# A change to a kernel

A Trainium2 kernel in raw Bass. Each change is traced through the code before it is run; then its result is given, and at the end why.

## The inputs

From the reference program:

~~~python
kernel_name = 'mk_xattn_ffn_d1_seqx_r8_f685d3'
~~~

The reference program's inputs, by name, type and shape:

~~~text
x: float32 [4, 256, 256]
ctx_512: float32 [4, 256, 64]
L0_xattn_Wq: float32 [64, 64]
L0_xattn_Wk: float32 [64, 64]
L0_xattn_gamma_raw: float32 []
L0_ffn_gate_w: float32 [8, 256]
L0_ffn_w1: float32 [8, 128, 256]
L0_ffn_w2: float32 [8, 256, 128]
L0_ffn_w3: float32 [8, 128, 256]
L0_ffn_ws1: float32 [128, 256]
L0_ffn_ws2: float32 [256, 128]
L0_ffn_ws3: float32 [128, 256]
~~~

## The kernel

This version passes the check below. Parts that the changes do not touch are left out, as marked.

~~~python
import concourse.bass as bass
from concourse import mybir
from contextlib import ExitStack
F32 = mybir.dt.float32
F32R = mybir.dt.float32r
ALU = mybir.AluOpType
ACT = mybir.ActivationFunctionType
P = 128
B = 4
N = 256
D = 256
DC = 64
HEADS = 4
T = N // P
KD = D // P
E = 8
INTER = 128
TOPK = int(N * 0.3)
SIM_SCALE = 1.0 / (float(DC // HEADS) ** 0.5 * HEADS)
# ... lines 20 to 30 stand in the diff
            return es.enter_context(nc.sbuf_tensor(name, shape, dt))
        def pb(name):
            return es.enter_context(nc.psum_tensor(name, [P, 512], F32))
        def sem(name):
            return es.enter_context(nc.semaphore(name))
        x_sb = sb("x_sb", [P, B, T, D])
        ctx_sb = sb("ctx_sb", [DC, B * N])
        wqk_sb = sb("wqk_sb", [DC, 2, DC])
        gamma_sb = sb("gamma_sb", [P, 1])
        gate_sb = sb("gate_sb", [P, KD, E])
        gate_r = sb("gate_r", [P, KD, 2, E], F32R)
        up_raw = sb("up_raw", [P, 1 + E, 2, KD, INTER])
        up_hi = sb("up_hi", [P, 1 + E, 2, KD, INTER], F32R)
        up_lo = sb("up_lo", [P, 1 + E, 2, KD, INTER], F32R)
        dn_raw = sb("dn_raw", [P, 1 + E, D])
        dn_hi = sb("dn_hi", [P, 1 + E, D], F32R)
        dn_lo = sb("dn_lo", [P, 1 + E, D], F32R)
        ident = sb("ident", [P, P])
# ... lines 49 to 54 stand in the diff
        g_quarter = sb("g_quarter", [P, 1])
        qkT = sb("qkT", [DC, 2, N])
# ... lines 57 to 62 stand in the diff
        mv1 = sb("mv1", [P, T, 2])
        var1 = sb("var1", [P, T])
        rs1 = sb("rs1", [P, T])
# ... lines 66 to 69 left out
        ln1 = sb("ln1", [P, T, N])
        base = sb("base", [P, T, N])
# ... lines 72 to 74 left out
        var2 = sb("var2", [P, T])
        rs2 = sb("rs2", [P, T])
        z = sb("z", [P, T, D])
# ... lines 78 to 83 stand in the diff
        rest = sb("rest", [P, T, E + FILL])
        lgd = sb("lgd", [P, T, E])
        ex = sb("ex", [P, T, E])
        exs = sb("exs", [P, T])
        exr = sb("exr", [P, T])
        chosen = sb("chosen", [P, T, E])
        exc = sb("exc", [P, T, E])
        comb = sb("comb", [P, T, E])
        comb_r = sb("comb_r", [P, T, 2, E], F32R)
        combT = sb("combT", [2 * E, N], F32R)
# ... lines 94 to 98 left out
        fin = [sb(f"fin{b}", [P, T, D]) for b in range(B)]
        ps_a = pb("ps_a")
        ps_b = pb("ps_b")
        ps_h = [pb("ps_h0"), pb("ps_h1")]
# ... lines 103 to 108 stand in the diff
        gate_in = sem("gate_in")
        w_in = [sem(f"w_in{s}") for s in range(SLOTS)]
        pool_self = sem("pool_self")
        act_self = sem("act_self")
# ... lines 113 to 124 stand in the diff
        sim_ready = sem("sim_ready")
# ... lines 126 to 131 stand in the diff
        maskT_ready = sem("maskT_ready")
        x1_ready = sem("x1_ready")
        stats2_ready = sem("stats2_ready")
# ... lines 135 to 144 left out
        combT_copied = sem("combT_copied")
# ... lines 146 to 153 left out
        down_done = sem("down_done")
        fin_ready = sem("fin_ready")
        out_done = sem("out_done")
# ... lines 157 to 168 stand in the diff
            for s in range(1, SLOTS):
                e = 2 * s - 2
# ... lines 171 to 176 stand in the diff
                sp.wait_ge(fin_ready, b + 1)
                sp.dma_start(out[b].rearrange("(t p) d -> p t d", p=P), fin[b][:, :, :]).then_inc(out_done, 16)
            sp.wait_ge(out_done, 16 * B)
        @block.gpsimd
        def _(pool):
            done = [0]
            def link(ins):
                done[0] += 1
# ... lines 185 to 192 stand in the diff
                pool.wait_ge(w_hi, 2 * s + 2)
                nc.gpsimd.tensor_tensor(dn_lo[:, a:z_], dn_raw[:, a:z_], dn_hi[:, a:z_].bitcast(F32),
                                        ALU.subtract).then_inc(w_lo, 1)
            def norm1(b):
                pool.wait_ge(stats1_ready, b + 1)
                link(nc.gpsimd.tensor_scalar(var1[:, :], mv1[:, :, 1], 1e-5, None, ALU.add))
                link(nc.gpsimd.tensor_tensor(rs1[:, :], var1[:, :], minus_half[:, :], ALU.pow))
                if b == 0:
                    pool.wait_ge(gamma_ready, 1)
                link(nc.gpsimd.tensor_scalar(c1[:, :], rs1[:, :], g_rest[:, 0:1], None, ALU.mult))
                nc.gpsimd.tensor_scalar(sc1[:, :], c1[:, :], 1.0, None, ALU.add)
                link(nc.gpsimd.tensor_tensor(mc1[:, :], mv1[:, :, 0], c1[:, :], ALU.mult))
                link(nc.gpsimd.tensor_scalar(bi1[:, :], mc1[:, :], -1.0, None, ALU.mult))
                for t in range(T):
# ... lines 207 to 212 stand in the diff
                                        ALU.mult, ALU.add).then_inc(sig_ready, 1)
            def add_masked(b):
                pool.wait_ge(masked_ready, T * (b + 1))
                nc.gpsimd.tensor_tensor(base[:, :, :], ln1[:, :, :], masked[:, :, :],
                                        ALU.add).then_inc(base_ready, 1)
            def norm2(b):
                pool.wait_ge(stats2_ready, b + 1)
                link(nc.gpsimd.tensor_scalar(var2[:, :], mv2[:, :, 1], 1e-5, None, ALU.add))
                nc.gpsimd.tensor_tensor(rs2[:, :], var2[:, :], minus_half[:, :], ALU.pow).then_inc(rs2_ready, 1)
            def exps(b):
                pool.wait_ge(lgd_ready, b + 1)
                nc.gpsimd.tensor_tensor(ex[:, :, :], euler[:, :, :], lgd[:, :, :], ALU.pow).then_inc(exp_ready, 1)
            def low_g(b, s):
                i = SLOTS * b + s
                w = N * len(experts_of(s))
# ... lines 228 to 272 stand in the diff
                act.wait_ge(w_in[s], 48)
                nc.scalar.activation(up_hi[:, a:z_], up_raw[:, a:z_], ACT.Copy).then_inc(w_hi, 1)
# ... lines 275 to 288 stand in the diff
                if b >= 2:
# ... lines 290 to 295 stand in the diff
                    act.wait_ge(spread_ready, 4 * b)
                nc.scalar.activation(combT[:, :], ps_a[0:2 * E, 0:N], ACT.Copy).then_inc(combT_copied, 1)
            def silu(b, s):
                i = SLOTS * b + s
                w = N * len(experts_of(s))
                act.wait_ge(h_ready, i + 1)
                if i >= 2:
                    act.wait_ge(prod_ready, i - 1)
                nc.scalar.activation(sil[i % 2][:, :w], ps_h[i % 2][:, :w], ACT.Silu).then_inc(silu_ready, 1)
            def high_g(b, s):
                i = SLOTS * b + s
                w = N * len(experts_of(s))
                if s == 0:
                    act.wait_ge(prod_ready, i + 1)
                else:
                    act.wait_ge(gc_ready, 4 * b + s)
                if i >= 3:
                    act.wait_ge(down_done, i - 2)
                nc.scalar.activation(g_hi[i % 3][:, :w], gc[i % 2][:, :w], ACT.Copy).then_inc(ghi_ready, 1)
            copy_qk(0)
# ... lines 316 to 341 stand in the diff
            def link(ins):
                done[0] += 1
                ins.then_inc(dve_self, 1)
                dve.wait_ge(dve_self, done[0])
            def stats(src, st, mv, ready):
                for t in range(T):
                    last = nc.vector.bn_stats(st[:, t, :], src[:, t, :])
                link(last)
                for t in range(T):
                    last = nc.vector.bn_aggr(mv[:, t, :], st[:, t, :])
                last.then_inc(ready, 1)
            def norm1(b):
                dve.wait_ge(x_in[b], 16)
# ... lines 355 to 384 stand in the diff
                if b >= 2:
                    dve.wait_ge(fin_ready, b - 1)
                nc.vector.tensor_tensor(x1[b % 2][:, :, :], base[:, :, :],
                                        ps_a[:, :].rearrange("p (t n) -> p t n", t=T), ALU.add).then_inc(x1_ready, 1)
                dve.wait_ge(x1_ready, b + 1)
                stats(x1[b % 2], st2, mv2, stats2_ready)
            def norm2(b):
                dve.wait_ge(rs2_ready, b + 1)
                dve.wait_ge(stats2_ready, b + 1)
                for t in range(T):
                    nc.vector.tensor_scalar(z[:, t, :], x1[b % 2][:, t, :], mv2[:, t, 0:1], rs2[:, t:t + 1],
                                            ALU.subtract, ALU.mult).then_inc(z_ready, 1)
            def low_z(b):
                dve.wait_ge(zhi_ready, b + 1)
                nc.vector.tensor_tensor(z_lo[b % 2][:, :, :], ps_b[:, :].rearrange("p (k n) -> p k n", k=KD),
                                        z_hi[b % 2][:, :, :].bitcast(F32), ALU.subtract).then_inc(zlo_ready, 1)
            def route_a(b):
                dve.wait_ge(logits_ready, b + 1)
                link(nc.vector.tensor_copy(lgp[:, :, :, :],
                                           ps_a[:, 0:T * 2 * E].rearrange("p (t a e) -> p t a e", t=T, a=2)))
                link(nc.vector.tensor_tensor(lgx[:, :, 0:E], lgp[:, :, 0, :], lgp[:, :, 1, :], ALU.add))
                for t in range(T):
                    last = nc.vector.max(lg8[:, t, :], lgx[:, t, 0:E])
                link(last)
                nc.vector.tensor_copy(take[:, :, 0:2], lg8[:, :, 0:2]).then_inc(dve_self, 1)
# ... lines 410 to 412 left out
                nc.vector.tensor_tensor(lgd[:, :, :], lgx[:, :, 0:E], lg8[:, :, 0:1].broadcast_to([P, T, E]),
                                        ALU.subtract).then_inc(lgd_ready, 1)
                dve.wait_ge(dve_self, done[0])
                for t in range(T):
                    last = nc.vector.match_replace(out=rest[:, t, :], in_to_replace=take[:, t, :],
                                                   in_values=lgx[:, t, :], imm_value=LOWEST)
                link(last)
                link(nc.vector.tensor_tensor(chosen[:, :, :], lgx[:, :, 0:E], rest[:, :, 0:E], ALU.not_equal))
            def route_b(b):
                dve.wait_ge(exp_ready, b + 1)
                nc.vector.tensor_reduce(exs[:, :], ex[:, :, :], axis=mybir.AxisListType.X, op=ALU.add)\
                    .then_inc(dve_self, 1)
                done[0] += 1
                nc.vector.tensor_tensor(exc[:, :, :], ex[:, :, :], chosen[:, :, :], ALU.mult)
                dve.wait_ge(dve_self, done[0])
                link(nc.vector.reciprocal(exr[:, :], exs[:, :]))
                link(nc.vector.tensor_tensor(comb[:, :, :], exc[:, :, :],
                                             exr[:, :].unsqueeze(2).broadcast_to([P, T, E]), ALU.mult))
                link(nc.vector.tensor_copy(comb_r[:, :, 0, :], comb[:, :, :]))
                nc.vector.tensor_tensor(comb_r[:, :, 1, :], comb[:, :, :], comb_r[:, :, 0, :].bitcast(F32),
                                        ALU.subtract).then_inc(comb_ready, 1)
            def gate_values(b, s):
                i = SLOTS * b + s
                w = N * len(experts_of(s))
                dve.wait_ge(silu_ready, i + 1)
                dve.wait_ge(u_ready, i + 1)
                if i >= 2:
                    dve.wait_ge(glo_ready, i - 1)
                if s == 0:
                    nc.vector.tensor_tensor(gc[i % 2][:, :w], sil[i % 2][:, :w], ps_u[i % 2][:, :w],
                                            ALU.mult).then_inc(prod_ready, 1)
                else:
                    nc.vector.tensor_tensor(prod[:, :w], sil[i % 2][:, :w], ps_u[i % 2][:, :w],
                                            ALU.mult).then_inc(prod_ready, 1)
                    dve.wait_ge(prod_ready, i + 1)
                    dve.wait_ge(spread_ready, 4 * b + s)
                    nc.vector.tensor_tensor(gc[i % 2][:, :w], prod[:, :w], ps_c[:, :w],
                                            ALU.mult).then_inc(gc_ready, 1)
            def residual2(b):
                dve.wait_ge(down_done, SLOTS * (b + 1))
# ... lines 453 to 464 stand in the diff
            residual1(0)
            norm2(0)
            low_z(0)
            dve.wait_ge(consts_ready, 1)
# ... lines 469 to 519 stand in the diff
                        last = nc.tensor.transpose(ps_a[:, j * N + t * P:j * N + (t + 1) * P],
                                                   masked[:, t, j * P:(j + 1) * P], ident[:, :])
                last.then_inc(maskT_ready, 1)
            def transpose_z(b):
                pe.wait_ge(tanh_ready, b + 1)
                for t in range(T):
                    pe.wait_ge(z_ready, T * b + t + 1)
                    for k in range(KD):
                        last = nc.tensor.transpose(ps_b[:, k * N + t * P:k * N + (t + 1) * P],
                                                   z[:, t, k * P:(k + 1) * P], ident[:, :])
                last.then_inc(zT_ready, 1)
            def logits(b):
                pe.wait_ge(zhi_ready, b + 1)
                if b == 0:
# ... lines 534 to 548 stand in the diff
                for t in range(T):
                    last = nc.tensor.transpose(ps_a[0:2 * E, t * P:(t + 1) * P],
                                               comb_r[:, t, :, :].rearrange("p a e -> p (a e)").bitcast(F32),
                                               ident[:, :])
                last.then_inc(combT_ready, 1)
            def up(b, s):
# ... lines 555 to 561 stand in the diff
                for a, (bank, ready) in enumerate(((ps_h, h_ready), (ps_u, u_ready))):
                    for n, e in enumerate(experts_of(s)):
                        dst = bank[i % 2][:, n * N:(n + 1) * N]
                        m = 0
                        for w, zz in ((up_hi, z_hi), (up_lo, z_hi), (up_hi, z_lo)):
                            for k in range(KD):
                                last = nc.tensor.matmul(dst, w[:, e, a, k, :], zz[b % 2][:, k, :],
                                                        start=(m == 0), stop=(m == 3 * KD - 1))
                                m += 1
                    last.then_inc(ready, 1)
            def spread(b, s):
# ... lines 573 to 579 stand in the diff
                    last = nc.tensor.matmul(ps_c[:, n * N:(n + 1) * N], pick_r[:, 2 * s - 2 + n, :], combT[:, :],
                                            start=True, stop=True)
                last.then_inc(spread_ready, 1)
            def down(b, s):
                i = SLOTS * b + s
                if s == 0 and b >= 1:
                    pe.wait_ge(fin_ready, b)
                pe.wait_ge(ghi_ready, i + 1)
                pe.wait_ge(glo_ready, i + 1)
                for n, e in enumerate(experts_of(s)):
                    for t in range(T):
                        tok = slice(n * N + t * P, n * N + (t + 1) * P)
                        for m, (g, w) in enumerate(((g_hi, dn_hi), (g_hi, dn_lo), (g_lo, dn_hi))):
                            last = nc.tensor.matmul(ps_y[:, t * D:(t + 1) * D], g[i % 3][:, tok], w[:, e, :],
                                                    start=(s == 0 and t == 0 and m == 0),
                                                    stop=(s == SLOTS - 1 and n == 1 and m == 2),
                                                    skip_group_check=True)
# ... lines 597 to 626 stand in the diff
    from concourse.bass_utils import run_bass_kernel_spmd
    f = {k: np.asarray(v) for k, v in inputs.items()}
    def up_layout(w):
        e = w.shape[0]
        return w.transpose(2, 0, 1).reshape(KD, P, e, INTER).transpose(1, 2, 0, 3)
# ... lines 632 to 639 stand in the diff
        "w3t": up_layout(f["L0_ffn_w3"]),
        "w2t": f["L0_ffn_w2"].transpose(2, 0, 1),
        "ws1t": up_layout(f["L0_ffn_ws1"][None])[:, 0],
        "ws3t": up_layout(f["L0_ffn_ws3"][None])[:, 0],
        "ws2t": f["L0_ffn_ws2"].T,
    }
    arrays = {f"in_{k}": np.ascontiguousarray(v) for k, v in arrays.items()}
# ... lines 647 to 649 left out
    args.append(nc.dram_tensor("out_x", (B, N, D), F32, kind="ExternalOutput").ap())
    attention_ffn(nc, *args)
    r = run_bass_kernel_spmd(nc, [arrays], core_ids=[0])
    return r.results[0]["out_x"]
~~~

## The check

Each version is built for the chip and then run in the instruction-level simulator with its race detector on. The run must end, and the outputs must be finite and agree with the reference within bounds. A version can fail by a data race, a semaphore race, a deadlock, NaN or inf, wrong values, a read of memory that it has not written, or a refusal by the build. The simulator fills memory that was never written with NaN and refuses most reads of bytes that still belong to an earlier tile.

## Change 1, to the kernel above

~~~diff
--- before.py
+++ after.py
@@ -20,11 +20,15 @@
 LOWEST = -3.0e38
 ROUNDS = (TOPK + 7) // 8
 KTH = (TOPK - 1) % 8
+WINDOW = 16
+AIM = TOPK - WINDOW // 2 - 1
+FIRST_PIVOT = 0.6
+DENSITY = 105.0
 FILL = 6
 SLOTS = 1 + E // 2
 def experts_of(slot):
     return [0] if slot == 0 else [2 * slot - 1, 2 * slot]
-def attention_ffn(nc, x, ctxT, wqT, wkT, gamma, gateT, w1t, w3t, w2t, ws1t, ws3t, ws2t, out):
+def attention_ffn(nc, x, ctxT, wqkT, gamma, gateT, w1t, w3t, w2t, ws1t, ws3t, ws2t, out):
     es = ExitStack()
     with es:
         def sb(name, shape, dt=F32):
@@ -49,6 +53,9 @@
         pick = sb("pick", [2 * E, E, P])
         pick_r = sb("pick_r", [2 * E, E, P], F32R)
         minus_half = sb("minus_half", [P, T])
+        plus_half = sb("plus_half", [P, T])
+        ones = sb("ones", [P, 1])
+        above = sb("above", [P, T, WINDOW])
         euler = sb("euler", [P, T, E])
         g_tanh = sb("g_tanh", [P, 1])
         g_rest = sb("g_rest", [P, 1])
@@ -57,6 +64,20 @@
         scores = sb("scores", [P, T, N])
         left = sb("left", [P, T, N])
         top8 = sb("top8", [P, T, 8])
+        st0 = sb("st0", [P, T, 6])
+        mv0 = sb("mv0", [P, T, 2])
+        dev = sb("dev", [P, T])
+        step = sb("step", [P, T])
+        pivot = [sb(f"pivot{i}", [P, T]) for i in range(3)]
+        delta = sb("delta", [P, T])
+        count = sb("count", [P, T])
+        over = sb("over", [P, T, N])
+        near = sb("near", [P, T, WINDOW])
+        place = sb("place", [P, T, WINDOW])
+        hit = sb("hit", [P, 1])
+        hits = sb("hits", [1, 1], mybir.dt.int32)
+        kth_pick = sb("kth_pick", [P, T, WINDOW])
+        kth = sb("kth", [P, T])
         sig = sb("sig", [P, T, N])
         masked = sb("masked", [P, T, N])
         st1 = sb("st1", [P, T, 6])
@@ -78,6 +99,7 @@
         z_hi = [sb(f"z_hi{i}", [P, KD, N], F32R) for i in range(2)]
         z_lo = [sb(f"z_lo{i}", [P, KD, N], F32R) for i in range(2)]
         lgx = sb("lgx", [P, T, E + FILL])
+        lgT = sb("lgT", [2 * E, N])
         lgp = sb("lgp", [P, T, 2, E])
         lg8 = sb("lg8", [P, T, 8])
         take = sb("take", [P, T, 8])
@@ -103,6 +125,7 @@
         ps_u = [pb("ps_u0"), pb("ps_u1")]
         ps_c = pb("ps_c")
         ps_y = pb("ps_y")
+        ctx0_in = sem("ctx0_in")
         ctx_in = sem("ctx_in")
         x_in = [sem(f"x_in{b}") for b in range(B)]
         gamma_in = sem("gamma_in")
@@ -113,12 +136,15 @@
         dve_self = sem("dve_self")
         ident_ready = sem("ident_ready")
         pick_ready = sem("pick_ready")
+        pick_rounded = sem("pick_rounded")
         consts_ready = sem("consts_ready")
+        above_ready = sem("above_ready")
         gamma_tanh = sem("gamma_tanh")
         gamma_ready = sem("gamma_ready")
         gate_hi = sem("gate_hi")
         gate_ready = sem("gate_ready")
         w_hi = sem("w_hi")
+        w_lo0 = sem("w_lo0")
         w_lo = sem("w_lo")
         qk_ready = sem("qk_ready")
         qk_copied = sem("qk_copied")
@@ -126,6 +152,14 @@
         sim_copied = sem("sim_copied")
         tanh_ready = sem("tanh_ready")
         sig_ready = sem("sig_ready")
+        stats0_ready = sem("stats0_ready")
+        step_ready = sem("step_ready")
+        pivot_ready = sem("pivot_ready")
+        hit_ready = sem("hit_ready")
+        hits_ready = sem("hits_ready")
+        fallback = [sem(f"fallback{b}") for b in range(B)]
+        lgT_ready = sem("lgT_ready")
+        lgT_copied = sem("lgT_copied")
         stats1_ready = sem("stats1_ready")
         base_ready = sem("base_ready")
         masked_ready = sem("masked_ready")
@@ -157,12 +191,9 @@
         block = es.enter_context(nc.Block())
         @block.sync
         def _(sp):
-            sp.dma_start(ctx_sb[:, :], ctxT).then_inc(ctx_in, 16)
-            sp.dma_start(wqk_sb[:, 0, :], wqT).then_inc(ctx_in, 16)
-            sp.dma_start(wqk_sb[:, 1, :], wkT).then_inc(ctx_in, 16)
+            sp.dma_start(wqk_sb[:, :, :], wqkT).then_inc(ctx0_in, 16)
+            sp.dma_start(ctx_sb[:, 0:N], ctxT[:, 0:N]).then_inc(ctx0_in, 16)
             sp.dma_start(x_sb[:, 0, :, :], x[0].rearrange("(t p) d -> p t d", p=P)).then_inc(x_in[0], 16)
-            sp.dma_start(gamma_sb[:, :], gamma.partition_broadcast(P)).then_inc(gamma_in, 16)
-            sp.dma_start(gate_sb[:, :, :], gateT).then_inc(gate_in, 16)
             sp.dma_start(up_raw[:, 0, 0, :, :], ws1t).then_inc(w_in[0], 16)
             sp.dma_start(up_raw[:, 0, 1, :, :], ws3t).then_inc(w_in[0], 16)
             sp.dma_start(dn_raw[:, 0, :], ws2t).then_inc(w_in[0], 16)
@@ -171,6 +202,8 @@
                 sp.dma_start(up_raw[:, 1 + e:3 + e, 0, :, :], w1t[:, e:e + 2, :, :]).then_inc(w_in[s], 16)
                 sp.dma_start(up_raw[:, 1 + e:3 + e, 1, :, :], w3t[:, e:e + 2, :, :]).then_inc(w_in[s], 16)
                 sp.dma_start(dn_raw[:, 1 + e:3 + e, :], w2t[:, e:e + 2, :]).then_inc(w_in[s], 16)
+                if s == 1:
+                    sp.dma_start(ctx_sb[:, N:], ctxT[:, N:]).then_inc(ctx_in, 16)
             for b in range(1, B):
                 sp.dma_start(x_sb[:, b, :, :], x[b].rearrange("(t p) d -> p t d", p=P)).then_inc(x_in[b], 16)
             for b in range(B):
@@ -185,8 +218,7 @@
                 ins.then_inc(pool_self, 1)
                 pool.wait_ge(pool_self, done[0])
             def lower_parts(s):
-                ps = experts_of(s)
-                a, z_ = ps[0], ps[-1] + 1
+                a, z_ = 2 * s - 1, 2 * s + 1
                 pool.wait_ge(w_hi, 2 * s + 1)
                 nc.gpsimd.tensor_tensor(up_lo[:, a:z_], up_raw[:, a:z_], up_hi[:, a:z_].bitcast(F32),
                                         ALU.subtract).then_inc(w_lo, 1)
@@ -207,6 +239,10 @@
                     last = nc.gpsimd.tensor_scalar(ln1[:, t, :], x_sb[:, b, t, :], sc1[:, t:t + 1],
                                                    bi1[:, t:t + 1], ALU.mult, ALU.add)
                 link(last)
+            def deviation(b):
+                pool.wait_ge(stats0_ready, b + 1)
+                link(nc.gpsimd.tensor_tensor(dev[:, :], mv0[:, :, 1], plus_half[:, :], ALU.pow))
+                nc.gpsimd.tensor_scalar(step[:, :], dev[:, :], 1.0 / DENSITY, None, ALU.mult).then_inc(step_ready, 1)
             def sigmoid(b):
                 pool.wait_ge(tanh_ready, b + 1)
                 nc.gpsimd.tensor_scalar(sig[:, :, :], sig[:, :, :], g_quarter[:, 0:1], g_quarter[:, 0:1],
@@ -228,45 +264,61 @@
                 pool.wait_ge(ghi_ready, i + 1)
                 nc.gpsimd.tensor_tensor(g_lo[i % 3][:, :w], gc[i % 2][:, :w], g_hi[i % 3][:, :w].bitcast(F32),
                                         ALU.subtract).then_inc(glo_ready, 1)
+            nc.gpsimd.memset(plus_half[:, :], 0.5)
+            nc.gpsimd.memset(minus_half[:, :], -0.5)
             nc.gpsimd.memset(ident[:, :], 0.0).then_inc(ident_ready, 1)
             pool.wait_ge(ident_ready, 1)
             nc.gpsimd.affine_select(out=ident[:, :], in_=ident[:, :], compare_op=ALU.not_equal, fill=1.0, base=0,
                                     pattern=[[-1, P]], channel_multiplier=1).then_inc(ident_ready, 1)
-            nc.gpsimd.memset(minus_half[:, :], -0.5)
+            nc.gpsimd.memset(ones[:, :], 1.0)
+            nc.gpsimd.iota(above[:, :, :], pattern=[[0, T], [-1, WINDOW]], base=TOPK - 1, channel_multiplier=0,
+                           allow_small_or_imprecise_dtypes=True).then_inc(above_ready, 1)
             nc.gpsimd.memset(euler[:, :, :], 2.718281828459045)
             nc.gpsimd.memset(lgx[:, :, :], LOWEST)
             nc.gpsimd.memset(take[:, :, :], LOWEST).then_inc(consts_ready, 1)
-            pool.wait_ge(consts_ready, 1)
+            deviation(0)
+            norm1(0)
+            sigmoid(0)
+            lower_parts(1)
             link(nc.gpsimd.memset(pick[:, :, :], 0.0))
             for half in range(2):
-                link(nc.gpsimd.affine_select(out=pick[:, :, :], in_=pick[:, :, :], compare_op=ALU.not_equal, fill=1.0,
-                                             base=-E * half, pattern=[[-1, E], [0, P]], channel_multiplier=1))
-            nc.gpsimd.tensor_copy(pick_r[:, :, :], pick[:, :, :]).then_inc(pick_ready, 1)
-            norm1(0)
-            lower_parts(0)
-            sigmoid(0)
-            for s in range(1, SLOTS):
-                lower_parts(s)
+                last = nc.gpsimd.affine_select(out=pick[:, :, :], in_=pick[:, :, :], compare_op=ALU.not_equal,
+                                               fill=1.0, base=-E * half, pattern=[[-1, E], [0, P]],
+                                               channel_multiplier=1)
+                if half == 0:
+                    link(last)
+            last.then_inc(pick_ready, 1)
+            lower_parts(2)
             add_masked(0)
             norm2(0)
+            lower_parts(3)
             exps(0)
+            lower_parts(4)
             for b in range(B):
                 low_g(b, 0)
+                if b == 0:
+                    sigmoid(1)
+                    deviation(1)
                 if b + 1 < B:
                     norm1(b + 1)
                 low_g(b, 1)
-                if b + 1 < B:
-                    sigmoid(b + 1)
                 low_g(b, 2)
+                if b + 1 < B:
+                    add_masked(b + 1)
                 low_g(b, 3)
+                if b + 1 < B:
+                    norm2(b + 1)
                 low_g(b, 4)
                 if b + 1 < B:
-                    add_masked(b + 1)
-                    norm2(b + 1)
                     exps(b + 1)
+                if b + 2 < B:
+                    sigmoid(b + 2)
+                    deviation(b + 2)
         @block.scalar
         def _(act):
             nc.scalar.preload_act_table(ACT.Silu)
+            act.dma_start(gamma_sb[:, :], gamma.partition_broadcast(P)).then_inc(gamma_in, 16)
+            act.dma_start(gate_sb[:, :, :], gateT).then_inc(gate_in, 16)
             def upper_parts(s):
                 ps = experts_of(s)
                 a, z_ = ps[0], ps[-1] + 1
@@ -275,14 +327,16 @@
                 nc.scalar.activation(dn_hi[:, a:z_], dn_raw[:, a:z_], ACT.Copy).then_inc(w_hi, 1)
             def copy_qk(b):
                 act.wait_ge(qk_ready, b + 1)
-                nc.scalar.activation(qkT[:, :, :], ps_b[0:DC, :].rearrange("p (a n) -> p a n", a=2),
-                                     ACT.Copy).then_inc(qk_copied, 1)
+                for a in range(2):
+                    nc.scalar.activation(qkT[:, a, :], ps_b[a * DC:(a + 1) * DC, 0:N], ACT.Copy)\
+                        .then_inc(qk_copied, 1)
             def copy_scores(b):
-                act.wait_ge(sim_ready, b + 1)
                 v = ps_b[:, :].rearrange("p (t n) -> p t n", t=T)
                 if b >= 1:
                     act.wait_ge(masked_ready, T * b)
-                nc.scalar.activation(scores[:, :, :], v, ACT.Copy).then_inc(sim_copied, 1)
+                for t in range(T):
+                    act.wait_ge(sim_ready, T * b + t + 1)
+                    nc.scalar.activation(scores[:, t, :], v[:, t, :], ACT.Copy).then_inc(sim_copied, 1)
                 nc.scalar.activation(sig[:, :, :], v, ACT.Tanh, scale=SIM_SCALE / 2).then_inc(tanh_ready, 1)
             def high_z(b):
                 act.wait_ge(zT_ready, b + 1)
@@ -290,6 +344,9 @@
                     act.wait_ge(u_ready, SLOTS * (b - 1))
                 nc.scalar.activation(z_hi[b % 2][:, :, :], ps_b[:, :].rearrange("p (k n) -> p k n", k=KD),
                                      ACT.Copy).then_inc(zhi_ready, 1)
+            def copy_logits(b):
+                act.wait_ge(lgT_ready, b + 1)
+                nc.scalar.activation(lgT[:, :], ps_a[0:2 * E, 0:N], ACT.Copy).then_inc(lgT_copied, 1)
             def copy_combT(b):
                 act.wait_ge(combT_ready, b + 1)
                 if b >= 1:
@@ -316,26 +373,36 @@
             copy_scores(0)
             act.wait_ge(gamma_in, 16)
             nc.scalar.activation(g_tanh[:, :], gamma_sb[:, :], ACT.Tanh, scale=0.5).then_inc(gamma_tanh, 1)
+            for s in range(SLOTS):
+                upper_parts(s)
             act.wait_ge(gate_in, 16)
             nc.scalar.activation(gate_r[:, :, 0, :], gate_sb[:, :, :], ACT.Copy).then_inc(gate_hi, 1)
-            for s in range(SLOTS):
-                upper_parts(s)
+            act.wait_ge(pick_ready, 1)
+            nc.scalar.activation(pick_r[:, :, :], pick[:, :, :], ACT.Copy).then_inc(pick_rounded, 1)
             high_z(0)
+            copy_logits(0)
+            copy_qk(1)
             for b in range(B):
                 silu(b, 0)
                 high_g(b, 0)
-                if b + 1 < B:
-                    copy_qk(b + 1)
+                if b == 0:
+                    copy_scores(1)
                 silu(b, 1)
-                if b + 1 < B:
-                    copy_scores(b + 1)
                 copy_combT(b)
                 high_g(b, 1)
-                for s in range(2, SLOTS):
-                    silu(b, s)
-                    high_g(b, s)
+                silu(b, 2)
+                high_g(b, 2)
+                silu(b, 3)
+                high_g(b, 3)
                 if b + 1 < B:
                     high_z(b + 1)
+                silu(b, 4)
+                if b + 1 < B:
+                    copy_logits(b + 1)
+                high_g(b, 4)
+                if b + 2 < B:
+                    copy_qk(b + 2)
+                    copy_scores(b + 2)
         @block.vector
         def _(dve):
             done = [0]
@@ -355,30 +422,91 @@
                 if b >= 1:
                     dve.wait_ge(base_ready, b)
                 stats(x_sb[:, b], st1, mv1, stats1_ready)
-            def topk(b, first, last_):
-                if first == 0:
-                    dve.wait_ge(sim_copied, b + 1)
-                for r in range(first, last_):
-                    for t in range(T):
+            def above_pivot(b, n):
+                for t in range(T):
+                    last = nc.vector.tensor_scalar(over[:, t, :], scores[:, t, :], pivot[n][:, t:t + 1], 0.0,
+                                                   ALU.is_gt, ALU.add, accum_out=count[:, t:t + 1])
+                return last
+            def score_stats(b):
+                for t in range(T):
+                    dve.wait_ge(sim_copied, T * b + t + 1)
+                    last = nc.vector.bn_stats(st0[:, t, :], scores[:, t, :])
+                link(last)
+                for t in range(T):
+                    last = nc.vector.bn_aggr(mv0[:, t, :], st0[:, t, :])
+                last.then_inc(stats0_ready, 1)
+            def find_pivot(b):
+                dve.wait_ge(stats0_ready, b + 1)
+                dve.wait_ge(step_ready, b + 1)
+                link(nc.vector.scalar_tensor_tensor(pivot[0][:, :], dev[:, :], FIRST_PIVOT, mv0[:, :, 0],
+                                                    ALU.mult, ALU.add))
+                for n in range(2):
+                    link(above_pivot(b, n))
+                    link(nc.vector.scalar_tensor_tensor(delta[:, :], count[:, :], float(AIM), step[:, :],
+                                                        ALU.subtract, ALU.mult))
+                    link(nc.vector.tensor_tensor(pivot[n + 1][:, :], pivot[n][:, :], delta[:, :], ALU.add))
+            def drop_above(b):
+                link(above_pivot(b, 2))
+                link(nc.vector.scalar_tensor_tensor(left[:, :, :], over[:, :, :], LOWEST, scores[:, :, :],
+                                                    ALU.mult, ALU.add))
+            def take_near(b):
+                for t in range(T):
+                    nc.vector.max(near[:, t, 0:8], left[:, t, :]).then_inc(dve_self, 1)
+                    done[0] += 1
+                for t in range(T):
+                    dve.wait_ge(dve_self, done[0] - 1)
+                    nc.vector.match_replace(out=left[:, t, :], in_to_replace=near[:, t, 0:8],
+                                            in_values=left[:, t, :], imm_value=LOWEST).then_inc(dve_self, 1)
+                    done[0] += 1
+                for t in range(T):
+                    dve.wait_ge(dve_self, done[0] - 1 + t)
+                    last = nc.vector.max(near[:, t, 8:16], left[:, t, :])
+                dve.wait_ge(above_ready, 1)
+                link(nc.vector.tensor_tensor(place[:, :, :], above[:, :, :],
+                                             count[:, :].unsqueeze(2).broadcast_to([P, T, WINDOW]), ALU.is_equal))
+                if b >= 1:
+                    dve.wait_ge(hits_ready, b)
+                nc.vector.tensor_reduce(hit[:, :], place[:, :, :], axis=mybir.AxisListType.XY, op=ALU.add)\
+                    .then_inc(hit_ready, 1)
+                last = nc.vector.tensor_tensor(kth_pick[:, :, :], near[:, :, :], place[:, :, :], ALU.mult)
+                link(last)
+                link(nc.vector.tensor_reduce(kth[:, :], kth_pick[:, :, :], axis=mybir.AxisListType.X, op=ALU.add))
+            def check_hits(b):
+                dve.wait_ge(hits_ready, b + 1)
+                link(nc.vector.tensor_copy(hits[:, :], ps_a[0:1, 0:1]))
+                all_hits = dve.value_load(hits[0:1, 0:1], min_val=0, max_val=N)
+                with dve.If(all_hits < N):
+                    n = 0
+                    for r in range(ROUNDS):
                         src = scores if r == 0 else left
-                        if r > 0:
-                            dve.wait_ge(dve_self, done[0] - T + 1)
-                        nc.vector.max(top8[:, t, :], src[:, t, :]).then_inc(dve_self, 1)
-                        done[0] += 1
-                    if r == ROUNDS - 1:
-                        break
-                    for t in range(T):
-                        src = scores if r == 0 else left
-                        dve.wait_ge(dve_self, done[0] - T + 1)
-                        nc.vector.match_replace(out=left[:, t, :], in_to_replace=top8[:, t, :],
-                                                in_values=src[:, t, :], imm_value=LOWEST).then_inc(dve_self, 1)
-                        done[0] += 1
+                        for t in range(T):
+                            if r > 0:
+                                dve.wait_ge(fallback[b], n - 1)
+                            nc.vector.max(top8[:, t, :], src[:, t, :]).then_inc(fallback[b], 1)
+                            n += 1
+                        if r == ROUNDS - 1:
+                            break
+                        for t in range(T):
+                            dve.wait_ge(fallback[b], n - 1)
+                            nc.vector.match_replace(out=left[:, t, :], in_to_replace=top8[:, t, :],
+                                                    in_values=src[:, t, :], imm_value=LOWEST)\
+                                .then_inc(fallback[b], 1)
+                            n += 1
+                    dve.wait_ge(fallback[b], n)
+                    nc.vector.tensor_copy(kth[:, :], top8[:, :, KTH]).then_inc(fallback[b], 1)
+                    dve.wait_ge(fallback[b], n + 1)
             def mask(b):
                 dve.wait_ge(sig_ready, b + 1)
-                dve.wait_ge(dve_self, done[0])
-                for t in range(T):
-                    nc.vector.scalar_tensor_tensor(masked[:, t, :], scores[:, t, :], top8[:, t, KTH:KTH + 1],
+                for t in range(T):
+                    nc.vector.scalar_tensor_tensor(masked[:, t, :], scores[:, t, :], kth[:, t:t + 1],
                                                    sig[:, t, :], ALU.is_ge, ALU.mult).then_inc(masked_ready, 1)
+            def lower_parts0():
+                dve.wait_ge(w_hi, 1)
+                nc.vector.tensor_tensor(up_lo[:, 0], up_raw[:, 0], up_hi[:, 0].bitcast(F32),
+                                        ALU.subtract).then_inc(w_lo0, 1)
+                dve.wait_ge(w_hi, 2)
+                nc.vector.tensor_tensor(dn_lo[:, 0], dn_raw[:, 0], dn_hi[:, 0].bitcast(F32),
+                                        ALU.subtract).then_inc(w_lo0, 1)
             def residual1(b):
                 dve.wait_ge(maskT_ready, b + 1)
                 dve.wait_ge(base_ready, b + 1)
@@ -453,12 +581,17 @@
                 nc.vector.tensor_tensor(fin[b][:, :, :], x1[b % 2][:, :, :],
                                         ps_y[:, :].rearrange("p (t d) -> p t d", t=T), ALU.add).then_inc(fin_ready, 1)
             norm1(0)
+            score_stats(0)
             dve.wait_ge(gamma_tanh, 1)
             nc.vector.tensor_scalar(g_rest[:, :], g_tanh[:, :], -0.5, 0.5, ALU.mult, ALU.add)
             nc.vector.tensor_scalar(g_quarter[:, :], g_tanh[:, :], 0.125, 0.125, ALU.mult, ALU.add)\
                 .then_inc(gamma_ready, 1)
-            topk(0, 0, ROUNDS)
+            find_pivot(0)
+            drop_above(0)
+            take_near(0)
+            check_hits(0)
             mask(0)
+            lower_parts0()
             dve.wait_ge(gate_hi, 1)
             nc.vector.tensor_tensor(gate_r[:, :, 1, :], gate_sb[:, :, :], gate_r[:, :, 0, :].bitcast(F32),
                                     ALU.subtract).then_inc(gate_ready, 1)
@@ -469,51 +602,62 @@
             route_a(0)
             for b in range(B):
                 gate_values(b, 0)
-                route_b(b)
+                if b == 0:
+                    route_b(0)
+                    score_stats(1)
                 if b + 1 < B:
                     norm1(b + 1)
+                if b == 0:
+                    find_pivot(1)
+                if b >= 1:
+                    residual2(b - 1)
+                if b + 1 < B:
+                    drop_above(b + 1)
                 gate_values(b, 1)
                 if b + 1 < B:
-                    topk(b + 1, 0, 3)
+                    take_near(b + 1)
                 gate_values(b, 2)
                 if b + 1 < B:
-                    topk(b + 1, 3, 6)
+                    check_hits(b + 1)
+                    mask(b + 1)
                 gate_values(b, 3)
                 if b + 1 < B:
-                    topk(b + 1, 6, 9)
-                gate_values(b, 4)
-                if b + 1 < B:
-                    topk(b + 1, 9, ROUNDS)
-                    mask(b + 1)
                     residual1(b + 1)
                     norm2(b + 1)
                     low_z(b + 1)
-                    residual2(b)
+                gate_values(b, 4)
+                if b + 1 < B:
                     route_a(b + 1)
-                else:
-                    residual2(b)
+                if b + 2 < B:
+                    score_stats(b + 2)
+                if b + 1 < B:
+                    route_b(b + 1)
+                if b + 2 < B:
+                    find_pivot(b + 2)
+            residual2(B - 1)
         @block.tensor
         def _(pe):
             def project(b):
                 if b == 0:
-                    pe.wait_ge(ctx_in, 48)
+                    pe.wait_ge(ctx0_in, 32)
                 else:
+                    pe.wait_ge(ctx_in, 16)
                     pe.wait_ge(zlo_ready, b)
-                for a in range(2):
-                    last = nc.tensor.matmul(ps_b[0:DC, a * N:(a + 1) * N], wqk_sb[:, a, :],
-                                            ctx_sb[:, b * N:(b + 1) * N], start=True, stop=True)
-                last.then_inc(qk_ready, 1)
+                nc.tensor.matmul(ps_b[:, 0:N], wqk_sb[:, :, :].rearrange("p a c -> p (a c)"),
+                                 ctx_sb[:, b * N:(b + 1) * N], start=True, stop=True).then_inc(qk_ready, 1)
             def similar(b):
-                pe.wait_ge(qk_copied, b + 1)
-                for t in range(T):
-                    last = nc.tensor.matmul(ps_b[:, t * N:(t + 1) * N], qkT[:, 0, t * P:(t + 1) * P], qkT[:, 1, :],
-                                            start=True, stop=True)
-                last.then_inc(sim_ready, 1)
+                pe.wait_ge(qk_copied, 2 * b + 2)
+                for t in range(T):
+                    nc.tensor.matmul(ps_b[:, t * N:(t + 1) * N], qkT[:, 0, t * P:(t + 1) * P], qkT[:, 1, :],
+                                     start=True, stop=True).then_inc(sim_ready, 1)
+            def sum_hits(b):
+                if b >= 1:
+                    pe.wait_ge(combT_copied, b)
+                pe.wait_ge(ident_ready, 2)
+                pe.wait_ge(above_ready, 1)
+                pe.wait_ge(hit_ready, b + 1)
+                nc.tensor.matmul(ps_a[0:1, 0:1], ones[:, :], hit[:, :], start=True, stop=True).then_inc(hits_ready, 1)
             def transpose_masked(b):
-                if b == 0:
-                    pe.wait_ge(ident_ready, 2)
-                else:
-                    pe.wait_ge(combT_copied, b)
                 for t in range(T):
                     pe.wait_ge(masked_ready, T * b + t + 1)
                     for j in range(T):
@@ -534,15 +678,18 @@
                     pe.wait_ge(gate_ready, 1)
                 pe.wait_ge(zlo_ready, b + 1)
                 pe.wait_ge(x1_ready, b + 1)
-                for t in range(T):
-                    n = 0
-                    for zz in (z_hi, z_lo):
-                        for k in range(KD):
-                            last = nc.tensor.matmul(ps_a[:, t * 2 * E:(t + 1) * 2 * E],
-                                                    zz[b % 2][:, k, t * P:(t + 1) * P],
-                                                    gate_r[:, k, :, :].rearrange("p a e -> p (a e)"),
-                                                    start=(n == 0), stop=(n == 2 * KD - 1))
-                            n += 1
+                n = 0
+                for zz in (z_hi, z_lo):
+                    for k in range(KD):
+                        last = nc.tensor.matmul(ps_a[0:2 * E, 0:N], gate_r[:, k, :, :].rearrange("p a e -> p (a e)"),
+                                                zz[b % 2][:, k, :], start=(n == 0), stop=(n == 2 * KD - 1))
+                        n += 1
+                last.then_inc(lgT_ready, 1)
+            def transpose_logits(b):
+                pe.wait_ge(lgT_copied, b + 1)
+                for t in range(T):
+                    last = nc.tensor.transpose(ps_a[:, t * 2 * E:(t + 1) * 2 * E], lgT[:, t * P:(t + 1) * P],
+                                               ident[0:2 * E, 0:2 * E])
                 last.then_inc(logits_ready, 1)
             def transpose_comb(b):
                 pe.wait_ge(comb_ready, b + 1)
@@ -555,7 +702,10 @@
                 i = SLOTS * b + s
                 if b == 0:
                     pe.wait_ge(w_hi, 2 * s + 2)
-                    pe.wait_ge(w_lo, 2 * s + 2)
+                    if s == 0:
+                        pe.wait_ge(w_lo0, 2)
+                    else:
+                        pe.wait_ge(w_lo, 2 * s)
                 if i >= 2:
                     pe.wait_ge(silu_ready, i - 1)
                     pe.wait_ge(prod_ready, i - 1)
@@ -573,7 +723,7 @@
                 if s == 1:
                     pe.wait_ge(combT_copied, b + 1)
                 if b == 0 and s == 1:
-                    pe.wait_ge(pick_ready, 1)
+                    pe.wait_ge(pick_rounded, 1)
                 if b > 0 or s > 1:
                     pe.wait_ge(gc_ready, 4 * b + s - 1)
                 for n in range(2):
@@ -597,30 +747,46 @@
                 last.then_inc(down_done, 1)
             project(0)
             similar(0)
+            sum_hits(0)
             transpose_masked(0)
             transpose_z(0)
             logits(0)
+            project(1)
+            transpose_logits(0)
             for b in range(B):
                 up(b, 0)
-                if b + 1 < B:
-                    project(b + 1)
+                if b == 0:
+                    similar(1)
+                else:
+                    down(b - 1, 4)
                 up(b, 1)
-                if b + 1 < B:
-                    similar(b + 1)
                 transpose_comb(b)
                 spread(b, 1)
-                for s in range(2, SLOTS):
-                    up(b, s)
-                    down(b, s - 2)
-                    spread(b, s)
+                up(b, 2)
+                down(b, 0)
+                spread(b, 2)
+                if b + 1 < B:
+                    sum_hits(b + 1)
+                up(b, 3)
+                down(b, 1)
+                spread(b, 3)
                 if b + 1 < B:
                     transpose_masked(b + 1)
-                down(b, SLOTS - 2)
+                up(b, 4)
+                spread(b, 4)
                 if b + 1 < B:
                     transpose_z(b + 1)
-                down(b, SLOTS - 1)
+                down(b, 2)
                 if b + 1 < B:
                     logits(b + 1)
+                if b + 2 < B:
+                    project(b + 2)
+                down(b, 3)
+                if b + 1 < B:
+                    transpose_logits(b + 1)
+                if b + 2 < B:
+                    similar(b + 2)
+            down(B - 1, 4)
 def kernel(**inputs):
     import numpy as np
     import concourse.bacc as bacc
@@ -632,8 +798,7 @@
     arrays = {
         "x": f["x"],
         "ctxT": f["ctx_512"].transpose(2, 0, 1).reshape(DC, B * N),
-        "wqT": f["L0_xattn_Wq"].T,
-        "wkT": f["L0_xattn_Wk"].T,
+        "wqkT": np.stack([f["L0_xattn_Wq"].T, f["L0_xattn_Wk"].T], axis=1),
         "gamma": f["L0_xattn_gamma_raw"].reshape(1),
         "gateT": f["L0_ffn_gate_w"].T.reshape(KD, P, E).transpose(1, 0, 2),
         "w1t": up_layout(f["L0_ffn_w1"]),
~~~

### Trace

1. Hunks in order.
- Constants WINDOW=16, AIM=67, DENSITY; TOPK=76; one wqkT argument.
- New SBUF: plus_half, ones, above, st0, mv0, dev, step, pivot, delta, count, over, near, place, hit, hits, kth_pick, kth, lgT. About 3.5 KiB per partition of growth, so no sum is needed.
- New semaphores: ctx0_in, pick_rounded, above_ready, w_lo0, stats0_ready, step_ready, pivot_ready, hit_ready, hits_ready, fallback[b], lgT_ready, lgT_copied.
- SP: merged weight load, split ctx load. Gamma and gate loads move to ACT.
- Pool: deviation added, lower_parts for slots 1 to 4 only, pick and loop reordered.
- ACT: copy_qk in two halves, copy_scores per t, copy_logits, pick_r rounding.
- DVE: pivot search, take_near, check_hits with an If, lower_parts0, reordered loop.
- PE: one-matmul project, per-t sim_ready, sum_hits in ps_a, transposed logits, down(b,4) moved into the next trip.
- Host: np.stack for wqkT.

2. Loads. ctx0_in gets two DMAs, 32, and project(0) waits 32. The rest of ctx gives 16 on ctx_in, and project(1) waits 16. The stack with axis=1 gives [64,2,64], the shape of wqk_sb. Closed by `pe.wait_ge(ctx0_in, 32)`.

3. Pool constants. Does `norm1(0)` read minus_half too early? Both half memsets precede the ident memset, and `pool.wait_ge(ident_ready, 1)` follows. Each Q7 core works its own partitions in order, so that completion covers them. euler is read in exps(0), after many linked instructions. ones precedes iota, which raises above_ready, and sum_hits waits for it.

4. Pivot arithmetic. above[j]=75-j; place marks j=75-count. With count values above the pivot removed, near[j] is rank count+j+1=76. Correct. `over*LOWEST+scores` stays finite at -3e38; times place 0 it gives -0, not NaN. hit sums two t values, so 128 partitions give 256=N, and any miss takes the exact fallback.

5. take_near counts, starting at D. Two max instructions give D+2. match_replace t=0 waits D+1, and t=1 (done D+3) waits D+2. The final max instructions wait D+3 and D+4. Each wait names its own producer. The `hit` rewrite waits hits_ready b, so the PE has read the old value.

6. Fallback. Round 0: max to n=2; replaces wait 1 and 2, n=4. Round 1: max t=0 waits 3, t=1 waits 4. A separate semaphore per b means a skipped branch changes no other count. Final wait n+1 covers kth. The value_load of hits follows a link. Closed.

7. ps_a. sum_hits(b+1) waits combT_copied b+1, so the ACT read is over. check_hits copies ps_a with a link before mask, and transpose_masked waits masked_ready. logits waits x1_ready, copy_logits waits lgT_ready, transpose_logits waits lgT_copied. lgT [16,128] against ident[0:16,0:16] gives [128,16]. No overlap in ps_a.

8. ps_b, project. `ps_b[:, 0:N]` puts q on partitions 0-63 and k on 64-127. copy_qk reads starts 0 and 64 and raises qk_copied by 2; similar waits 2b+2. project(1) waits zlo_ready 1 and project(2) waits 2, so the last reader, low_z, is done. The Trainium skill does not say that ScalarE may move partitions 64-127 to 0-63; both starts are quadrant starts.

9. ps_b, similar against copy_scores. ps_b is [P,512] F32, exactly one 2 KiB bank. PE issues, for t=0 and t=1, `nc.tensor.matmul(ps_b[:, t * N:(t + 1) * N], ...).then_inc(sim_ready, 1)`. ACT does `act.wait_ge(sim_ready, T * b + t + 1)` and then reads `v[:, t, :]`. For b=0, sim_ready=1 releases the ACT read of columns 0-255 on all four quadrants. Is the t=1 matmul, which writes columns 256-511 of the same bank and quadrants, ordered against it? PE waits for nothing between the two, so it streams while ACT reads. Before the change sim_ready rose once, after the last matmul.
The Trainium skill's PSUM page says a TensorE write and a ScalarE read of one bank and quadrant collide even on disjoint columns, with an error and wrong data for the reader. For b=0 the earlier ACT wait, on qk_ready, is met (masked_ready is not used), so ACT is normally waiting at that point. The same happens for b=2 and b=3, and for b=1 once ACT reaches it. No line closes this.

10. Loop order, deadlock. b=0: PE similar(1) needs copy_qk(1), which ACT runs before the loop. copy_scores(1) needs masked_ready 2, from before DVE's loop. DVE score_stats(1) needs sim_copied 3 and 4; pool's sigmoid(1) and deviation(1) follow low_g(0,0). exps(0) precedes all of them, so route_b(0) proceeds.
Middle trip b=1: residual2(0) waits down_done 5, from down(0,4), issued after up(1,0). down(1,0) waits fin_ready 1, raised before DVE's gate_values(1,1). check_hits(2) needs sum_hits(2), issued after spread(1,2). add_masked(2) comes after low_g(1,2), and mask(2) before gate_values(1,3). high_z(2) precedes silu(1,4), and DVE low_z(2) precedes gate_values(1,4), with no cycle.
At the end, similar(3) waits for copy_qk(3) after high_g(1,4), which needs spread(1,4), already issued. Last trip: only down(3,4) and residual2(3) remain; fin_ready reaches 4.

11. Reuse. g_hi at i=5b+2 waits down_done 5b, satisfied by down(b-1,4) after up(b,0). mv0, dev and step are rewritten only after find_pivot of the prior batch in DVE order. count is next written after take_near. Slot weights: up(0,0) waits w_lo0 2, slot s waits w_lo 2s, and pool gives two per slot. Closed.

12. Weighing. Values, counts and queue order hold. The remaining fault is step 9: a ScalarE read of ps_b that nothing orders against the second TensorE write into the same bank. It is met in the first similar(0). The uncertainty is whether the check judges by bank or only by overlapping bytes, which are disjoint here. The forecast is a PSUM bank conflict.

Verdict before the run: it fails with a data race (chance of passing: 42 in 100).

### Result

The version failed with a data race.

~~~text
PsumBankConflict: PSUM bank conflict (core 0): Activation READ(ps_b) and the earlier PE WRITE(ps_b) both use PSUM bank 1, partitions 0-31, and nothing orders them: the earlier instruction is PE instruction #3 and engine Activation is only synchronized with PE instructions through #2.
Prior Instruction I-1415 :  PE Matmult out=[dt.float32@ps_b_set+256:[[512, 128], [1, 256]]] in=[dt.float32@qkT_set+256:[[512, 64], [1, 256]], dt.float32@qkT_set+128:[[512, 64], [1, 128]]] start_tensor_calc=True stop_tensor_calc=True tile_size=(64, 128) tile_position=(0, 0)  update:S[sim_ready]++1
Current Instruction I-288 : ACT Activation wait:S[sim_ready]>=1 out=[dt.float32@scores_set:[[512, 128], [1, 256]]] in=[dt.float32@ps_b_set:[[512, 128], [1, 256]], 0, 1, 0] func=ActivationFunctionType.Copy  update:S[sim_copied]++1
~~~

## Trying a fix

Step 9 found it: PE instruction #3, the t=1 matmul of `similar(0)`, writes bank 1 from column 256, while ACT I-288 waits only `sim_ready` >= 1, covering #2. The repair makes both score copies wait for both matmuls; `sim_copied` can stay per t.

~~~diff
--- before.py
+++ after.py
@@ -336,5 +336,5 @@
                     act.wait_ge(masked_ready, T * b)
                 for t in range(T):
-                    act.wait_ge(sim_ready, T * b + t + 1)
+                    act.wait_ge(sim_ready, T * (b + 1))
                     nc.scalar.activation(scores[:, t, :], v[:, t, :], ACT.Copy).then_inc(sim_copied, 1)
                 nc.scalar.activation(sig[:, :, :], v, ACT.Tanh, scale=SIM_SCALE / 2).then_inc(tanh_ready, 1)
~~~

`similar` raises `sim_ready` twice per batch, so `T * (b + 1)` is reached exactly when both matmuls of batch b are complete, and no PE write to ps_b is left when ACT reads. The next PE write, `transpose_z`, waits for `tanh_ready`. PE waits for nothing from ACT between the two matmuls, so no deadlock is added. The main risk is a hidden fault in the If branch, the pivot search or the 64-partition copy in `copy_qk`. Chance of passing: 83 in 100.

The patched version passed the check.

The run confirms that, in the simulator, with both score copies held until `T * (b + 1)`, no conflict is left and the outputs agree; it was not run on a chip. The patch cures the fault. It gives up the overlap of the first score copy with the second matmul, while the per-t `sim_copied` still lets `score_stats` start on t=0 early. No other printed place needs the same mending. None of the change's other hunks was tested alone.

## Why change 1 failed

The rule is per bank and 32-partition quadrant, not per byte, as the Trainium skill's PSUM page states. Before the change, `similar` raised `sim_ready` once, on `last`, and TensorE matmuls complete in order, so one wait placed every ScalarE read after both writes.

A chip is exposed too. By that page, an overlap of a TensorE write and a ScalarE read in one bank and quadrant raises `PSUM_COLLISION` even on disjoint columns, and colliding readers mostly get wrong data. A chip run of this kernel: not run.

The trace in hindsight. The forecast was right, and step 9 decided it. The result settles the doubt in step 12, whether the check judges by bank or by overlapping bytes: it judges by bank. Step 8 left open whether ScalarE may move partitions 64-127 to 0-63; the patched version, which keeps that copy, built and ran in the simulator, which settles nothing for a chip. The trace named no second fault, and the passing run showed none.

To carry over. When a change splits one completion signal into one per piece so that a reader can start earlier, check whether the pieces share a PSUM bank and quadrant: the next TensorE write there needs an order against the first ScalarE or VectorE read, even with disjoint columns.
